# A change to a kernel

A Trainium2 kernel in raw Bass for eight cores. Each change is traced through the code before it is run; then its result is given, and at the end why.

## The reference

~~~python
import numpy as np
import jax
import jax.numpy as jnp
def _softmax(x, axis=-1):
    return jax.nn.softmax(x, axis=axis)
def _gelu(x):
    return jax.nn.gelu(x, approximate=True)
def _silu(x):
    return jax.nn.silu(x)
def _sigmoid(x):
    return jax.nn.sigmoid(x)
def _layernorm(x, axis=-1, eps=1e-5):
    m = jnp.mean(x, axis=axis, keepdims=True)
    v = jnp.var(x, axis=axis, keepdims=True)
    return (x - m) / jnp.sqrt(v + eps)
def _scatter_add(tgt, idx, src, axis=0):
    return tgt.at[idx].add(src)
def _segment_sum(src, seg, n):
    return jax.ops.segment_sum(src, seg, n)
kernel_name = 'mk_seq_postln_d1_jaxref_1024_14341f'
def setup_inputs(seed: int = 0):
    np.random.seed(seed)
    _w = jnp.asarray
    def _L0_attn_setup():
        import jax, jax.numpy as jnp
        import numpy as np
        B, S, H = (2, 8192, 1024)
        NUM_HEADS = 16
        HEAD_DIM = H // NUM_HEADS
        KERNEL = 7
        DILATION = 1
        SCALE = 1.0 / np.sqrt(HEAD_DIM)
        key = jax.random.key(seed)
        ks = jax.random.split(key, 9)
        init = 0.02
        return {'hidden_states': jax.random.normal(ks[0], (B, S, H), dtype=jnp.float32), 'w_q': jax.random.normal(ks[1], (H, H), dtype=jnp.float32) * init, 'b_q': jnp.zeros((H,), dtype=jnp.float32), 'w_k': jax.random.normal(ks[2], (H, H), dtype=jnp.float32) * init, 'b_k': jnp.zeros((H,), dtype=jnp.float32), 'w_v': jax.random.normal(ks[3], (H, H), dtype=jnp.float32) * init, 'b_v': jnp.zeros((H,), dtype=jnp.float32), 'w_o': jax.random.normal(ks[4], (H, H), dtype=jnp.float32) * init, 'b_o': jnp.zeros((H,), dtype=jnp.float32)}
    _L0_attn_in = _L0_attn_setup()
    def _L0_ffn_setup():
        import jax, jax.numpy as jnp
        import numpy as np
        B, T, C, E, K = (4, 4096, 1024, 8, 2)
        H = 4 * C
        key = jax.random.key(seed)
        ks = jax.random.split(key, 7)
        s = 0.02
        return {'x': jax.random.normal(ks[0], (B, T, C), jnp.float32), 'gate_w': jax.random.normal(ks[1], (C, E), jnp.float32) * s, 'gate_b': jnp.zeros((E,), jnp.float32), 'w1': jax.random.normal(ks[2], (E, C, H), jnp.float32) * s, 'b1': jnp.zeros((E, H), jnp.float32), 'w2': jax.random.normal(ks[3], (E, H, C), jnp.float32) * s, 'b2': jnp.zeros((E, C), jnp.float32)}
    _L0_ffn_in = _L0_ffn_setup()
    _d = {
        "L0_attn_hidden_states": _L0_attn_in["hidden_states"],
        "L0_attn_w_q": _L0_attn_in["w_q"],
        "L0_attn_b_q": _L0_attn_in["b_q"],
        "L0_attn_w_k": _L0_attn_in["w_k"],
        "L0_attn_b_k": _L0_attn_in["b_k"],
        "L0_attn_w_v": _L0_attn_in["w_v"],
        "L0_attn_b_v": _L0_attn_in["b_v"],
        "L0_attn_w_o": _L0_attn_in["w_o"],
        "L0_attn_b_o": _L0_attn_in["b_o"],
        "L0_ffn_gate_w": _L0_ffn_in["gate_w"],
        "L0_ffn_gate_b": _L0_ffn_in["gate_b"],
        "L0_ffn_w1": _L0_ffn_in["w1"],
        "L0_ffn_b1": _L0_ffn_in["b1"],
        "L0_ffn_w2": _L0_ffn_in["w2"],
        "L0_ffn_b2": _L0_ffn_in["b2"],
    }
    _x0 = _d["L0_attn_hidden_states"]
    _d["L0_attn_hidden_states"] = jax.random.normal(jax.random.fold_in(jax.random.key(seed), 1), (2, 8192, 1024), dtype=_x0.dtype)
    del _x0
    return _d
def reference(L0_attn_hidden_states, L0_attn_w_q, L0_attn_b_q, L0_attn_w_k, L0_attn_b_k, L0_attn_w_v, L0_attn_b_v, L0_attn_w_o, L0_attn_b_o, L0_ffn_gate_w, L0_ffn_gate_b, L0_ffn_w1, L0_ffn_b1, L0_ffn_w2, L0_ffn_b2):
    def _L0_attn_ref(hidden_states, w_q, b_q, w_k, b_k, w_v, b_v, w_o, b_o):
        import jax, jax.numpy as jnp
        import numpy as np
        B, S, H = (2, 8192, 1024)
        NUM_HEADS = 16
        HEAD_DIM = H // NUM_HEADS
        KERNEL = 7
        DILATION = 1
        SCALE = 1.0 / np.sqrt(HEAD_DIM)
        b, s, h = hidden_states.shape
        q = hidden_states @ w_q + b_q
        k = hidden_states @ w_k + b_k
        v = hidden_states @ w_v + b_v
        q = q.reshape(b, s, NUM_HEADS, HEAD_DIM).transpose(0, 2, 1, 3)
        k = k.reshape(b, s, NUM_HEADS, HEAD_DIM).transpose(0, 2, 1, 3)
        v = v.reshape(b, s, NUM_HEADS, HEAD_DIM).transpose(0, 2, 1, 3)
        offsets = (jnp.arange(KERNEL) - KERNEL // 2) * DILATION
        idx = jnp.arange(s)[:, None] + offsets[None, :]
        valid = (idx >= 0) & (idx < s)
        idx_c = jnp.clip(idx, 0, s - 1)
        k_win = k[:, :, idx_c, :]
        v_win = v[:, :, idx_c, :]
        scores = jnp.einsum('bhsd,bhskd->bhsk', q, k_win) * SCALE
        scores = jnp.where(valid[None, None], scores, -jnp.inf)
        attn = jax.nn.softmax(scores, axis=-1)
        out = jnp.einsum('bhsk,bhskd->bhsd', attn, v_win)
        out = out.transpose(0, 2, 1, 3).reshape(b, s, h)
        return out @ w_o + b_o
    def _L0_ffn_ref(x, gate_w, gate_b, w1, b1, w2, b2):
        import jax, jax.numpy as jnp
        import numpy as np
        B, T, C, E, K = (4, 4096, 1024, 8, 2)
        H = 4 * C
        b, t, c = x.shape
        e = gate_w.shape[1]
        xf = x.reshape(-1, c)
        n = xf.shape[0]
        logits = xf @ gate_w + gate_b
        top_w, top_i = jax.lax.top_k(logits, K)
        top_w = jax.nn.softmax(top_w, axis=-1)
        comb = jnp.zeros((n, e), xf.dtype).at[jnp.arange(n)[:, None], top_i].add(top_w)
        out = jnp.zeros_like(xf)
        for ei in range(e):
            h = jax.nn.relu(xf @ w1[ei] + b1[ei])
            y = h @ w2[ei] + b2[ei]
            out = out + comb[:, ei:ei + 1] * y
        return out.reshape(b, t, c)
    x = L0_attn_hidden_states
    x = _layernorm(x + _L0_attn_ref(x, L0_attn_w_q, L0_attn_b_q, L0_attn_w_k, L0_attn_b_k, L0_attn_w_v, L0_attn_b_v, L0_attn_w_o, L0_attn_b_o), axis=-1)
    x = _layernorm(x + _L0_ffn_ref(x, L0_ffn_gate_w, L0_ffn_gate_b, L0_ffn_w1, L0_ffn_b1, L0_ffn_w2, L0_ffn_b2), axis=-1)
    return x
~~~

## The kernel

This version passes the check below. Parts that the changes do not touch are left out, as marked.

~~~python
import numpy as np
from contextlib import ExitStack
import concourse.bass as bass
import concourse.mybir as mybir
from concourse.bass_utils import run_bass_kernel_spmd
from concourse.alu_op_type import AluOpType
F32 = mybir.dt.float32
BF16 = mybir.dt.bfloat16
I32 = mybir.dt.int32
AF = mybir.ActivationFunctionType
AX = mybir.AxisListType
SEQ = 8192
D = 1024
CORE_T = 2048
NE = 8
HF = 4096
NG = 4
# ... lines 18 to 27 left out
CAP = 576
ROWS = 2048
XROWS = NE * ROWS
DMA_SEMS = ("sSET", "sSETp", "sXB0", "sXB1", "sXB2", "sXB3", "sWQA", "sWQB", "sWKA", "sWKB",
# ... lines 32 to 38 stand in the diff
        self.nc = nc
        names = list(DMA_SEMS) + ["sPE", "sACT", "sDVE", "sPL"]
        self.h = {n: stack.enter_context(nc.semaphore(n)) for n in names}
# ... lines 42 to 45 left out
    def op(self, eng, fn, waits=(), inc=None, k=1):
        ev = None
        if inc is not None:
            self.v[inc] += k
            ev = (inc, self.v[inc])
        ws = tuple(w for w in waits if w is not None)
        self.q[eng].append((fn, ws, inc, k))
        return ev
    def flush(self, name):
        q = self.q
        self.q = {e: [] for e in ENGS}
        with self.nc.Block(name) as blk:
            for eng in ENGS:
# ... lines 59 to 61 left out
                def body(engobj, ops=ops, eng=eng):
                    for fn, waits, incname, k in ops:
# ... lines 64 to 72 left out
                            inst.then_inc(self.h[incname], k)
                getattr(blk, _DEC[eng])(body)
        for n in self.v:
# ... lines 76 to 99 stand in the diff
            lambda e: e.dma_start(
                w1b[g][:].rearrange("p (c n) -> p c n", c=8),
                w1_d.ap()[e_i, :, g * GCOLS:(g + 1) * GCOLS].rearrange("(c p) n -> p c n", p=128)),
            waits=[h_ev.get((e_i - 1, g * 8 + 7))], inc="sW1_%d" % g, k=16)
    def load_w2(e_i, g):
        w2_ev[(e_i, g)] = p.op(
            "pool",
            lambda e: e.dma_start(
                w2b[g][:].rearrange("p (c n) -> p c n", c=8),
# ... lines 109 to 156 stand in the diff
        wm = [w1_ev[(e_i, g)]]
        if j >= 2:
            wm.append(relu_ev[(e_i, j - 2)])
        else:
            wm += [xt_ev[(e_i, tt)] for tt in range(TT + 1)]
        for k in range(8):
            for n in range(2):
                last = p.op(
# ... lines 165 to 172 left out
        h_ev[(e_i, j)] = last
        relu_ev[(e_i, j)] = p.op(
            "act",
            lambda e: e.activation(
# ... lines 177 to 189 stand in the diff
            for fs in range(2):
                if t < TT:
                    out = pY[pb][:, fs * 512: fs * 512 + 512]
# ... lines 193 to 196 left out
                last = p.op(
# ... lines 198 to 200 left out
                        w2b[g][:, (j % 8) * D + fs * 512: (j % 8) * D + fs * 512 + 512],
                        start=(j == 0), stop=(j == 31)),
                    waits=w if fs == 0 else (),
# ... lines 204 to 259 stand in the diff
        sb3 = lambda n, s, d: S3.enter_context(nc.sbuf_tensor(name + "_" + n, s, d))
        NB = 4
        xl = [sb3("x%d" % i, [128, D], F32) for i in range(NB)]
# ... lines 263 to 267 left out
        xl_ev, ga_ev, gb_ev, r2_ev, ap_ev, so_ev = ({} for _ in range(6))
        def fetch(t):
            b, par = t % NB, t % 2
            w = [ap_ev.get(t - NB), r2_ev.get(t - NB)]
            xl_ev[t] = p.op("sp", lambda e: e.dma_start(xl[b][:], x1_d.ap()[t * 128: t * 128 + 128, :]),
                            waits=w + [xl_ev.get(t - 2)], inc="sXL%d" % par, k=16)
            ga_ev[t] = p.op("pool", lambda e: e.indirect_dma_start(
                ya[b][:], None, yd_d.ap(),
                bass.IndirectOffsetOnAxis(slot[:, 2 * t: 2 * t + 1], 0)),
                waits=w + [ga_ev.get(t - 2)], inc="sGA%d" % par, k=16)
            gb_ev[t] = p.op("pool", lambda e: e.indirect_dma_start(
                yb[b][:], None, yd_d.ap(),
                bass.IndirectOffsetOnAxis(slot[:, 2 * t + 1: 2 * t + 2], 0)),
                waits=[gb_ev.get(t - 2)], inc="sGB%d" % par, k=16)
        for t in range(3):
            fetch(t)
        for t in range(16):
            b, par, s0 = t % NB, t % 2, (t % NB) * 16
            r1 = p.op("dve", lambda e, b=b, t=t: e.scalar_tensor_tensor(
# ... lines 287 to 297 left out
            ln = p.op("act", lambda e, s0=s0: e.activation(
                st[:, s0 + 14: s0 + 15], st[:, s0 + 13: s0 + 14], AF.Ln, scale=1.0, bias=eps_ap),
                waits=[ag], inc="sACT")
            rs = p.op("act", lambda e, s0=s0: e.activation(
                st[:, s0 + 14: s0 + 15], st[:, s0 + 14: s0 + 15], AF.Exp, scale=-0.5),
                waits=[ln], inc="sACT")
            nm = p.op("dve", lambda e, s0=s0: e.scalar_tensor_tensor(
                st[:, s0 + 15: s0 + 16], st[:, s0 + 12: s0 + 13], -1.0, st[:, s0 + 14: s0 + 15],
                AluOpType.mult, AluOpType.mult), waits=[rs], inc="sDVE")
            ap_ev[t] = p.op("act", lambda e, b=b, par=par, s0=s0: e.activation(
                og[par][:], ya[b][:], AF.Identity, scale=st[:, s0 + 14: s0 + 15],
                bias=st[:, s0 + 15: s0 + 16]), waits=[nm, so_ev.get(t - 2)], inc="sACT")
            if t + 3 < 16:
                fetch(t + 3)
            so_ev[t] = p.op("sp", lambda e, par=par, t=t: e.dma_start(
                out_d.ap()[t * 128: t * 128 + 128, :], og[par][:]),
                waits=[ap_ev[t]], inc="sO%d" % par, k=16)
        p.op("sp", lambda e: e.nop(), waits=[("sO0", p.v["sO0"]), ("sO1", p.v["sO1"])])
# ... lines 316 to 324 stand in the diff
            sb4 = lambda n, s, d: S4.enter_context(nc.sbuf_tensor("g_" + n, s, d))
            ps4 = lambda n, s, d: S4.enter_context(nc.psum_tensor("g_" + n, s, d))
            sem = lambda n: S4.enter_context(nc.semaphore("g" + n))
# ... lines 328 to 334 left out
            b2f = sb4("b2f", [128, D], F32)
            b1 = sb4("b1", [128, 32], F32)
            cur = sb4("cur", [1, 4], I32)
            ys = sb4("ys", [128, D], F32)
# ... lines 339 to 341 left out
            fX, fW, fV, fP, fA, fD, fS, fC, fG = (sem(n) for n in ("X", "W", "V", "P", "A", "D", "S", "C", "G"))
            nc.vector.memset(xs[:], 0.0).then_inc(fD, 1)
            nc.vector.memset(ys[:], 0.0).then_inc(fD, 1)
            nc.sync.wait_ge(fD, 2)
            with nc.Fori(0, XROWS // 128) as z:
                nc.sync.dma_start(xg_d.ap()[bass.ds(z * 128, 128), :], xs[:]).then_inc(fX, 16)
                nc.sync.dma_start(yg_d.ap()[bass.ds(z * 128, 128), :], ys[:]).then_inc(fX, 16)
                nc.sync.wait_ge(fX, 32)
                nc.all_engine_barrier()
                nc.gpsimd.sem_clear(fX)
                nc.all_engine_barrier()
            for t in range(16):
                nc.gpsimd.dma_start(xs[:], v["x1_d"].ap()[t * 128:(t + 1) * 128, :]).then_inc(fG, 16)
                nc.gpsimd.wait_ge(fG, 16 + 48 * t)
                for k in range(2):
                    nc.gpsimd.indirect_dma_start(
                        xg_d.ap(), bass.IndirectOffsetOnAxis(v["slot"][:, 2 * t + k: 2 * t + k + 1], 0),
# ... lines 359 to 368 stand in the diff
            nc.all_engine_barrier()
            with nc.Fori(0, NE) as ex:
                nc.sync.dma_start(cur[0:1, 0:1], cnt_d.ap()[:, bass.ds(ex, 1)]).then_inc(fX, 16)
                nc.sync.wait_ge(fX, 16)
                nc.all_engine_barrier()
                nc.gpsimd.sem_clear(fX)
                nc.all_engine_barrier()
# ... lines 376 to 384 stand in the diff
                        nc.tensor.wait_ge(fX, 48)
                        for c in range(8):
                            tr = nc.tensor.transpose(pT[:, c * 128:(c + 1) * 128], xs[:, c * 128:(c + 1) * 128], id_bf[:])
                        tr.then_inc(fP, 1)
                        nc.scalar.wait_ge(fX, 48)
                        nc.scalar.wait_ge(fP, 1)
                        nc.scalar.copy(xT[:], pT[:]).then_inc(fA, 1)
                        for g in range(NG):
# ... lines 393 to 418 left out
                            for j in range(8):
                                nc.scalar.activation(
                                    hb[:, j * 128:(j + 1) * 128], pHg[:, j * 128:(j + 1) * 128], AF.Relu,
                                    bias=b1[:, g * 8 + j:g * 8 + j + 1], scale=1.0).then_inc(fA, 1)
# ... lines 423 to 444 left out
class Attn:
    def __init__(self, p, v, sb, ps):
# ... lines 447 to 452 left out
        self.pb = [sb("pb%d" % i, [128, D], BF16) for i in range(2)]
# ... lines 454 to 456 left out
        self.xr = [sb("xr%d" % i, [128, D], F32) for i in range(4)]
# ... lines 458 to 460 left out
        self.sm = [sb("sm%d" % i, [128, 16], F32) for i in range(2)]
        self.st = [sb("st%d" % i, [128, 20], F32) for i in range(4)]
        self.lgs = sb("lgs", [128, 16 * NE], F32)
# ... lines 464 to 470 stand in the diff
        self.pO = ps("pO", [128, 1024], F32)
        self.pj = [ps("pj%d" % i, [128, 512], F32) for i in range(2)]
# ... lines 473 to 479 left out
        self.rt_ev = None
# ... lines 481 to 500 left out
    def load_x(self, n):
        c, i, r, rows = self.tiles[n]
# ... lines 503 to 506 left out
    def x_trans(self, n):
        c, i, r, rows = self.tiles[n]
        b, k = n % 4, self.tr_bank()
        id_bf = self.v["id_bf"]
        for d in range(8):
            ev = self.p.op(
# ... lines 513 to 527 left out
    def qk(self, c, w, j):
# ... lines 529 to 532 left out
        for d in range(8):
            ev = self.p.op(
# ... lines 535 to 641 left out
    def o_trans(self, u):
# ... lines 643 to 660 left out
        src = self.tr[k][:].rearrange("p (d n) -> p d n", d=8)
        dst = self.oT[:].rearrange("p (d n) -> p d n", d=8)
        first = segs[0][0]
        last = segs[-1][0] + segs[-1][2] - 1
# ... lines 665 to 674 left out
    def value_bias(self):
        p, v = self.p, self.v
        for f in range(2):
            k = self.pj_bank()
            for part in range(2):
                for d in range(8):
                    ev = p.op(
# ... lines 682 to 699 left out
    def o_proj(self, t):
        p = self.p
        b, st = t % 4, self.st[t % 4]
        xr = self.xr[b]
# ... lines 704 to 706 left out
        for f in range(2):
            k = self.pj_bank()
            for d in range(8):
                ev = p.op(
# ... lines 711 to 716 left out
            a = self.pj_free[k] = p.op(
                "dve", lambda e, f=f, k=k: e.tensor_add(xr[:, f * 512: f * 512 + 512], self.pj[k][:],
                                                        xr[:, f * 512: f * 512 + 512]),
                waits=[ev, self.xa_ev[t]], inc="sDVE")
            bn.append(p.op("dve", lambda e, f=f: e.bn_stats(st[:, f * 6: f * 6 + 6],
                                                            xr[:, f * 512: f * 512 + 512]),
                           waits=[a, self.ap_ev.get(t - 4)], inc="sDVE"))
        self.bn_ev[t] = bn[1]
    def norm(self, t, cast):
        p = self.p
        b, st = t % 4, self.st[t % 4]
        xr = self.xr[b]
        ag = p.op("dve", lambda e: e.bn_aggr(st[:, 12:14], st[:, 0:12]), waits=[self.bn_ev[t]], inc="sDVE")
        ln = p.op("act", lambda e: e.activation(st[:, 14:15], st[:, 13:14], AF.Ln, scale=1.0, bias=self.v["eps"]),
                  waits=[ag], inc="sACT")
        rs = p.op("act", lambda e: e.activation(st[:, 14:15], st[:, 14:15], AF.Exp, scale=-0.5),
                  waits=[ln], inc="sACT")
        nm = p.op("dve", lambda e: e.scalar_tensor_tensor(
            st[:, 15:16], st[:, 12:13], -1.0, st[:, 14:15], AluOpType.mult, AluOpType.mult),
            waits=[rs], inc="sDVE")
# ... lines 737 to 745 stand in the diff
            inc="sDVE" if cast == "dve" else "sPL")
    def gate(self, t):
        p = self.p
        k = self.tr_bank()
        for d in range(8):
            ev = p.op(
# ... lines 752 to 757 left out
        self.x1_ev[t] = self.tr_free[k] = p.op(
            "act", lambda e, k=k: e.copy(x1T[:], self.tr[k][:]), waits=[ev, self.g_pe.get(t - 2)], inc="sACT")
    def logits(self, t):
# ... lines 761 to 763 left out
        for d in range(8):
            ev = p.op(
# ... lines 766 to 774 left out
    def route_masks(self, t0, n):
        p = self.p
        dv = lambda fn, w: p.op("dve", fn, waits=w, inc="sDVE")
# ... lines 778 to 780 left out
        rs = [self.rs[:, i * 4: i * 4 + n] for i in range(6)]
# ... lines 782 to 791 left out
        e = dv(lambda e: e.scalar_tensor_tensor(rw[2], rw[1], self.v["neg"], lg, AluOpType.mult, AluOpType.add), [e])
# ... lines 793 to 816 left out
    def route_slots(self, t0, n):
        p = self.p
        dv = lambda fn, w: p.op("dve", fn, waits=w, inc="sDVE")
        g3 = lambda ap: ap.rearrange("p (g e) -> p g e", e=NE)
        rw = [g3(self.rw[:, i * 32: i * 32 + n * NE]) for i in range(8)]
        rs = [self.rs[:, i * 4: i * 4 + n] for i in range(6)]
        sl = self.v["slot"][:].rearrange("p (t k) -> p t k", k=2)
# ... lines 824 to 827 left out
        s_ev = dv(lambda e: e.reduce_max(sl[:, t0:t0 + n, 1], rw[7], axis=AX.X), [e, f])
        for t in range(t0, t0 + n):
            for q in range(2):
                self.sc_ev[t] = p.op(
# ... lines 832 to 835 left out
                    waits=[s_ev, self.cb_ev[t], self.v["z_done"][0]], inc="sSC%d" % (t % 8), k=16)
        for g in range(n):
            self.ms_ev = dv(lambda e, g=g: e.tensor_add(self.msum[:], self.msum[:],
                                                        self.msk[:, (t0 + g) * NE:(t0 + g + 1) * NE]),
                            [self.rp_ev, self.ms_ev])
        d_ev = dv(lambda e: e.tensor_sub(rs[2], rs[1], rs[0]), [self.mk_ev])
        x_ev = p.op("act", lambda e: e.activation(rs[3], rs[2], AF.Exp), waits=[d_ev], inc="sACT")
# ... lines 843 to 853 stand in the diff
                 waits=[ev, self.rt_ev], inc="sDVE")
        p.op("dve", lambda e: e.tensor_copy(cnts[:, 0:8], self.rw[:, 0:8]), waits=[f], inc="sDVE")
# ... lines 856 to 867 stand in the diff
    wA = v["wA"]
    def load_w(key, i, src, sem, c0, c1):
        w_ev[key] = p.op("pool", lambda e: e.dma_start(
            wA[i][:].rearrange("p (c n) -> p c n", c=8)[:, :, c0:c1],
            src.ap().rearrange("(c p) n -> p c n", p=128)[:, :, c0:c1]), inc=sem, k=16)
    a.ms_ev = p.op("dve", lambda e: e.tensor_scalar(a.msum[:], v["consts"][:, 12:20], 1.0 / 128, None, AluOpType.mult),
                   waits=[v["ev_setup"]], inc="sDVE")
    a.rt_ev = None
# ... lines 876 to 902 left out
    for c, w0, s0, s1 in ((1, 1, 0, 2), (2, 0, 3, 6), (3, 0, 7, 10), (4, 0, 11, 14)):
# ... lines 904 to 981 left out
    p.op("pool", lambda e: e.nop(), waits=[("sSC%d" % i, p.v["sSC%d" % i]) for i in range(8)])
    p.op("sp", lambda e: e.nop(), waits=[("sX1S%d" % i, p.v["sX1S%d" % i]) for i in range(4)])
    p.flush("attention")
def zero_lists(p, v, waits):
    z = p.op("dve", lambda e: e.memset(v["zz"][:], 0.0), inc="sDVE")
    for ex in range(NE):
        zdst = v["xg_d"].ap()[ex * ROWS: ex * ROWS + CAP, :].rearrange("r n -> (r n)").rearrange(
            "(p r c) -> p r c", p=128, c=512)
        ev = p.op("sp", lambda e, zdst=zdst: e.dma_start(
# ... lines 991 to 996 stand in the diff
    wq_d = nc.dram_tensor("wq", [D, D], F32, kind="ExternalInput")
    wk_d = nc.dram_tensor("wk", [D, D], F32, kind="ExternalInput")
    wv_d = nc.dram_tensor("wv", [D, D], F32, kind="ExternalInput")
    wo_d = nc.dram_tensor("wo", [D, D], F32, kind="ExternalInput")
    w1_d = nc.dram_tensor("w1", [NE, D, HF], F32, kind="ExternalInput")
    w2_d = nc.dram_tensor("w2", [NE, HF, D], F32, kind="ExternalInput")
# ... lines 1003 to 1006 left out
    bo_d = nc.dram_tensor("bo", [1, D], F32, kind="ExternalInput")
    gb_d = nc.dram_tensor("gb", [1, NE], F32, kind="ExternalInput")
# ... lines 1009 to 1019 stand in the diff
    with ExitStack() as S0:
# ... lines 1021 to 1034 stand in the diff
            with ExitStack() as SA:
                sb = lambda n, s, d: SA.enter_context(nc.sbuf_tensor("a_" + n, s, d))
                ps = lambda n, s, d: SA.enter_context(nc.psum_tensor("a_" + n, s, d))
# ... lines 1038 to 1051 left out
                for dst, src in ((id_bf[:], ident_d.ap()), (gwb[:], gw_d.ap()), (rt[:], rt_d.ap())):
                    ev_setup_p = p.op("pool", lambda e, dst=dst, src=src: e.dma_start(dst, src),
                                      inc="sSETp", k=16)
# ... lines 1055 to 1060 stand in the diff
                e2 = p.op("dve", lambda e: e.tensor_sub(bvr[:], bv[:], r8(bvw[0])[:, :, 0]), waits=[e1], inc="sDVE")
                bvw_ev = p.op("dve", lambda e: e.tensor_copy(r8(bvw[1]), bc8(bvr[:])), waits=[e2], inc="sDVE")
# ... lines 1063 to 1069 stand in the diff
    return nc
def _make_masks(chunk):
    i = np.arange(128)[:, None]
# ... lines 1073 to 1075 left out
    last = band & ((w <= 60) | (i < 64)) if chunk == 3 else band
    return np.concatenate([np.where(m, 0.0, NEG) for m in (first, band, last)], axis=1).astype(np.float32)
def kernel(L0_attn_hidden_states, L0_attn_w_q, L0_attn_b_q, L0_attn_w_k, L0_attn_b_k,
           L0_attn_w_v, L0_attn_b_v, L0_attn_w_o, L0_attn_b_o, L0_ffn_gate_w,
           L0_ffn_gate_b, L0_ffn_w1, L0_ffn_b1, L0_ffn_w2, L0_ffn_b2):
    f32 = np.float32
    arr = lambda a: np.ascontiguousarray(np.asarray(a, dtype=f32))
    x = arr(L0_attn_hidden_states).reshape(16384, D)
# ... lines 1084 to 1090 stand in the diff
    consts[:, 12:20] = np.arange(8) * float(ROWS)
    rt = np.ones((128, 256), dtype=f32)
    rt[:, 0:128] = np.triu(rt[:, 0:128], 1)
# ... lines 1094 to 1102 left out
    for c in range(8):
        batch, chunk = c // 4, c % 4
        r0 = batch * SEQ + chunk * CORE_T
# ... lines 1106 to 1119 left out
~~~

## The check

Each version is built for the chip and then run in the instruction-level simulator with its race detector on. The run must end, and the outputs must be finite and agree with the reference within bounds. A version can fail by a data race, a semaphore race, a deadlock, NaN or inf, wrong values, a read of memory that it has not written, or a refusal by the build. The simulator fills memory that was never written with NaN and refuses most reads of bytes that still belong to an earlier tile. The race detector takes semaphore waits and drains, with what follows from them, as order. Queue order serves between TensorE's matmuls and transposes, except in the row-tile case below; on another engine it does not order a compute instruction's write after an earlier compute instruction's read, whatever the distance. It also counts as data races, when nothing orders them, two engines on one PSUM bank and 32-partition quadrant, reads included; two matmuls from different row tiles of one tiling mode into one bank and quadrant; and two Pool instructions in which different Q7 cores both read or both write the same 16 partitions, the cores being counted from each operand's start partition. A wait on an engine's compute instruction covers its earlier compute instructions. Most reads of SBUF or PSUM bytes last written under another tensor's name are refused, padding included.

## Change 1, to the kernel above

~~~diff
--- before.py
+++ after.py
@@ -32,7 +32,8 @@
             "sWV", "sWO", "sXR0", "sXR1", "sXR2", "sXR3", "sZ",
             "sX1S0", "sX1S1", "sX1S2", "sX1S3", "sSC0", "sSC1", "sSC2", "sSC3", "sSC4", "sSC5", "sSC6", "sSC7",
             "sW1_0", "sW1_1", "sW1_2", "sW1_3", "sW2_0", "sW2_1", "sW2_2", "sW2_3",
-            "sXG", "sB2", "sYS0", "sYS1", "sXL0", "sXL1", "sGA0", "sGA1", "sGB0", "sGB1",
+            "sXG", "sB2", "sYS0", "sYS1", "sYS2", "sYS3", "sYS4", "sG0", "sG1", "sG2", "sG3", "sG4",
+            "sLI", "sLS", "sLL", "sXL0", "sXL1", "sGA0", "sGA1", "sGB0", "sGB1",
             "sO0", "sO1")
 class Prog:
     def __init__(self, nc, stack):
@@ -76,24 +77,35 @@
             if n not in DMA_SEMS:
                 self.floor[n] = self.v[n]
 def emit_experts(nc, p, S2, v, w1_ev):
-    w1_d, w2_d, b2_d, xg_d, yd_d = v["w1_d"], v["w2_d"], v["b2_d"], v["xg_d"], v["yd_d"]
-    id_bf, b1pc = v["id_bf"], v["b1pc"]
+    w1_d, w2_d, b2_d, xg_d, out_d, l_d = v["w1_d"], v["w2_d"], v["b2_d"], v["xg_d"], v["out_d"], v["l_d"]
+    id_bf, b1pc, eps = v["id_bf"], v["b1pc"], v["eps"]
     HC = CAP // 2
     sb2 = lambda n, s, d: S2.enter_context(nc.sbuf_tensor("m_" + n, s, d))
     ps2 = lambda n, s, d: S2.enter_context(nc.psum_tensor("m_" + n, s, d))
+    TT = CAP // 128
+    REM = CAP - TT * 128
     w1b = v["wA"]
     w2b = [sb2("w2b%d" % i, [128, 8 * D], BF16) for i in range(NG)]
     hT = sb2("hT", [128, 32 * CAP], BF16)
-    xgs = sb2("xgs", [128, 5 * D], BF16)
+    xgs = sb2("xgs", [128, TT * D + 512], BF16)
     xgT = sb2("xgT", [128, 8 * CAP], BF16)
-    ysb = [sb2("ysb%d" % i, [128, D], F32) for i in range(2)]
+    zb = [sb2("z%d" % i, [128, D if i < TT else 512], F32) for i in range(TT + 1)]
     b2f = sb2("b2f", [128, D], F32)
-    b2h = sb2("b2h", [128, 512], F32)
+    lst = sb2("lst", [128, NE * (TT + 1) * 4], I32)
+    oms = sb2("oms", [128, NE * (TT + 1)], F32)
+    rix = sb2("rix", [128, NE], I32)
+    fst = sb2("fst", [128, (TT + 1) * 20], F32)
     pH = [ps2("pH%d" % i, [128, 1024], F32) for i in range(2)]
     pY = [ps2("pY%d" % i, [128, 1024], F32) for i in range(2)]
-    TT = CAP // 128
-    REM = CAP - TT * 128
-    w2_ev, h_ev, relu_ev, y_ev, xg_ev, xt_ev, ev_ev, st_ev, b2_ev, tr_ev = ({} for _ in range(10))
+    lst4 = lst[:].rearrange("p (e t n) -> p e t n", e=NE, t=TT + 1)
+    lsf4 = lst[:].bitcast(F32).rearrange("p (e t n) -> p e t n", e=NE, t=TT + 1)
+    w2_ev, h_ev, relu_ev, y_ev, xg_ev, xt_ev, b2_ev, tr_ev = ({} for _ in range(8))
+    g_ev, mix_ev, z_ev, ms_ev, ap_ev, st_ev = ({} for _ in range(6))
+    limits = {}
+    def limit(e, n):
+        if n not in limits:
+            limits[n] = e.to_reg(n)
+        return limits[n]
     def load_w1(e_i, g):
         w1_ev[(e_i, g)] = p.op(
             "pool",
@@ -109,48 +121,131 @@
                 w2_d.ap()[e_i, g * GCOLS:(g + 1) * GCOLS, :].rearrange("(c p) n -> p c n", p=128)),
             waits=[y_ev.get((e_i - 1, TT, g))], inc="sW2_%d" % g, k=16)
     def load_xg(e_i):
-        prev = [tr_ev.get((e_i - 1, TT))]
         p.op("sp",
              lambda e: e.dma_start(
                  xgs[:, 0:TT * D].rearrange("p (t n) -> p t n", t=TT),
                  xg_d.ap()[e_i * ROWS: e_i * ROWS + TT * 128, :].rearrange("(t p) n -> p t n", p=128)),
-             waits=prev, inc="sXG", k=16)
-        xg_ev[e_i] = p.op(
-            "sp",
-            lambda e: e.dma_start(
-                xgs[0:REM, TT * D:(TT + 1) * D],
-                xg_d.ap()[e_i * ROWS + TT * 128: e_i * ROWS + CAP, :]),
-            waits=(), inc="sXG", k=16)
+             waits=[tr_ev.get((e_i - 1, TT))], inc="sXG", k=16)
+        for h in range(2):
+            xg_ev[e_i] = p.op(
+                "sp",
+                lambda e, h=h: e.dma_start(
+                    xgs[h * 64: h * 64 + REM, TT * D: TT * D + 512],
+                    xg_d.ap()[e_i * ROWS + TT * 128: e_i * ROWS + CAP, h * 512: h * 512 + 512]),
+                waits=(), inc="sXG", k=16)
     def load_b2(e_i):
-        pv = [ev_ev.get((e_i - 1, TT))]
-        row = b2_d.ap()[e_i:e_i + 1, :]
-        p.op("sp", lambda e: e.dma_start(b2f[:], row.to_broadcast([128, D])),
-             waits=pv, inc="sB2", k=16)
-        for q in range(2):
-            b2_ev[e_i] = p.op(
-                "sp",
-                lambda e, q=q: e.dma_start(b2h[q * 64:(q + 1) * 64, :],
-                                           row[:, q * 512:(q + 1) * 512].to_broadcast([64, 512])),
-                waits=(), inc="sB2", k=16)
+        b2_ev[e_i] = p.op("sp", lambda e: e.dma_start(b2f[:], b2_d.ap()[e_i:e_i + 1, :].to_broadcast([128, D])),
+                          waits=[mix_ev.get((e_i - 1, i)) for i in (TT, TT - 1)], inc="sB2", k=16)
+    def scatter_lists():
+        for t in range(16):
+            for k in range(2):
+                ev = p.op("pool", lambda e, t=t, k=k: e.indirect_dma_start(
+                    l_d.ap(), bass.IndirectOffsetOnAxis(v["slot"][:, 2 * t + k: 2 * t + k + 1], 0),
+                    v["rec"][:, (2 * t + k) * 4: (2 * t + k) * 4 + 4], None),
+                    waits=[("sLI", p.v["sLI"])], inc="sLS", k=16)
+        return ev
+    def load_lists(scattered):
+        for e_i in range(NE):
+            p.op("sp", lambda e, e_i=e_i: e.dma_start(
+                lst4[:, e_i, 0:TT, :],
+                l_d.ap()[e_i * ROWS: e_i * ROWS + TT * 128, :].rearrange("(t p) n -> p t n", p=128)),
+                waits=[scattered], inc="sLL", k=16)
+            for h in range(2):
+                ev = p.op("sp", lambda e, e_i=e_i, h=h: e.dma_start(
+                    lst4[h * 64: h * 64 + REM, e_i, TT, :],
+                    l_d.ap()[e_i * ROWS + TT * 128: e_i * ROWS + CAP, :]), waits=(), inc="sLL", k=16)
+        o = p.op("dve", lambda e: e.tensor_scalar(
+            oms[:].rearrange("p (e t) -> p e t", e=NE), lsf4[:, :, :, 2], -1.0, 1.0, AluOpType.mult, AluOpType.add),
+            waits=[ev], inc="sDVE")
+        r = p.op("dve", lambda e: e.tensor_scalar(
+            rix[:], lst4[:, :, TT, 0], 2.0, v["half"], AluOpType.mult, AluOpType.add),
+            waits=[ev], inc="sDVE")
+        return [ev, r, o, zero_ev]
+    def index(e_i, t):
+        if t < TT:
+            return out_d.ap(), lst4[:, e_i, t, 0:1], CORE_T - 1
+        return out_d.ap().rearrange("r (h n) -> (r h) n", h=2), rix[:, e_i: e_i + 1], 2 * CORE_T - 1
+    def fetch(e_i, t):
+        src, ix, top = index(e_i, t)
+        g_ev[(e_i, t)] = p.op(
+            "pool", lambda e: e.indirect_dma_start(
+                zb[t][:], None, src, bass.IndirectOffsetOnAxis(ix, 0), bounds_check=limit(e, top), oob_is_err=False),
+            waits=lists + [st_ev.get((e_i - 1, i)) for i in range(TT + 1)], inc="sG%d" % t, k=16)
+    def store(e_i, t):
+        dst, ix, top = index(e_i, t)
+        st_ev[(e_i, t)] = p.op(
+            "pool", lambda e: e.indirect_dma_start(
+                dst, bass.IndirectOffsetOnAxis(ix, 0), zb[t][:], None, bounds_check=limit(e, top), oob_is_err=False),
+            waits=[ap_ev[(e_i, t)]], inc="sYS%d" % t, k=16)
+    def mix(e_i, t):
+        z = zb[t]
+        parts = [(0, 128, 0, D)] if t < TT else [(h * 64, h * 64 + 64, h * 512, h * 512 + 512) for h in range(2)]
+        for r0, r1, c0, c1 in parts:
+            w = lsf4[r0:r1, e_i, t, 1:2]
+            mix_ev[(e_i, t)] = p.op(
+                "dve", lambda e, w=w, r0=r0, r1=r1, c0=c0, c1=c1: e.scalar_tensor_tensor(
+                    z[r0:r1, 0:c1 - c0], b2f[r0:r1, c0:c1], w, z[r0:r1, 0:c1 - c0], AluOpType.mult, AluOpType.add),
+                waits=[g_ev[(e_i, t)], b2_ev[e_i]], inc="sDVE")
+    def add_y(e_i, t):
+        z, pb, n = zb[t], pY[t % 2], D if t < TT else 512
+        c = lambda i, k=1, r0=0, r1=128: fst[r0:r1, t * 20 + i: t * 20 + i + k]
+        w, s = lsf4[:, e_i, t, 1:2], lsf4[:, e_i, t, 2:3]
+        dv = lambda fn, waits: p.op("dve", fn, waits=waits, inc="sDVE")
+        a = z_ev[(e_i, t)] = dv(lambda e: e.scalar_tensor_tensor(z[:], pb[:, 0:n], w, z[:], AluOpType.mult, AluOpType.add),
+                                [y_ev[(e_i, t, NG - 1)], mix_ev[(e_i, t)]])
+        for q in range(n // 512):
+            b = dv(lambda e, q=q: e.bn_stats(c(6 * q, 6), z[:, q * 512: q * 512 + 512]),
+                   [a, ap_ev.get((e_i - 1, t))])
+        m = dv(lambda e: e.bn_aggr(c(12, 2), c(0, 6 * (n // 512))), [b])
+        if t < TT:
+            ms_ev[(e_i, t)] = dv(lambda e: e.scalar_tensor_tensor(
+                c(16), c(12), -1.0, s, AluOpType.mult, AluOpType.mult), [m])
+        else:
+            x1 = dv(lambda e: e.tensor_copy(c(6, 2, 0, 64), c(12, 2, 64, 128)), [m])
+            x2 = dv(lambda e: e.tensor_copy(c(6, 2, 64, 128), c(12, 2, 0, 64)), [m])
+            s2 = dv(lambda e: e.tensor_add(c(8, 2), c(12, 2), c(6, 2)), [x1, x2])
+            d1 = dv(lambda e: e.tensor_sub(c(10), c(12), c(6)), [x1, x2])
+            d2 = dv(lambda e: e.scalar_tensor_tensor(c(11), c(10), 0.5, c(10), AluOpType.mult, AluOpType.mult), [d1])
+            dv(lambda e: e.tensor_add(c(13), c(9), c(11)), [s2, d2])
+            ms_ev[(e_i, t)] = dv(lambda e: e.scalar_tensor_tensor(
+                c(16), c(8), -0.5, s, AluOpType.mult, AluOpType.mult), [s2])
+    def finish(e_i, t):
+        z = zb[t]
+        c = lambda i: fst[:, t * 20 + i: t * 20 + i + 1]
+        s, o = lsf4[:, e_i, t, 2:3], oms[:, e_i * (TT + 1) + t: e_i * (TT + 1) + t + 1]
+        ac = lambda fn, waits: p.op("act", fn, waits=waits, inc="sACT")
+        l = ac(lambda e: e.activation(c(14), c(13), AF.Ln, scale=1.0 if t < TT else 0.5, bias=eps), [ms_ev[(e_i, t)]])
+        r = ac(lambda e: e.activation(c(14), c(14), AF.Exp, scale=-0.5), [l])
+        k = ac(lambda e: e.activation(c(15), c(14), AF.Identity, scale=s, bias=o), [r])
+        b = ac(lambda e: e.activation(c(17), c(16), AF.Identity, scale=c(15)), [k])
+        ap_ev[(e_i, t)] = ac(lambda e: e.activation(z[:], z[:], AF.Identity, scale=c(15), bias=c(17)), [b])
     def gather_T(e_i, tt):
         rows = 128 if tt < TT else REM
-        bank = pH[tt % 2][:, 0:512].bitcast(BF16)
+        bank = pH[tt % 2][:].bitcast(BF16)
         wt = [xg_ev[e_i], xt_ev.get((e_i, tt - 2))]
         if tt < 2:
             wt += [relu_ev.get((e_i - 1, 30 + tt)), h_ev.get((e_i - 1, 31))]
         for c in range(8):
+            if tt < TT:
+                src, idn, o = xgs[:, tt * D + c * 128: tt * D + c * 128 + 128], id_bf[:], c * 128
+            else:
+                h = c // 4
+                src = xgs[h * 64: h * 64 + 64, TT * D + (c % 4) * 128: TT * D + (c % 4) * 128 + 128]
+                idn = id_bf[h * 64: h * 64 + 64, h * 64: h * 64 + 64]
+                o = h * D + (c % 4) * 128
             last = p.op(
                 "pe",
-                lambda e, c=c: e.transpose(bank[:, c * 128: c * 128 + rows],
-                                           xgs[0:rows, tt * D + c * 128: tt * D + c * 128 + 128],
-                                           id_bf[0:rows, 0:rows]),
+                lambda e, src=src, idn=idn, o=o: e.transpose(bank[:, o: o + rows], src, idn),
                 waits=wt if c == 0 else (), inc="sPE" if c == 7 else None)
         tr_ev[(e_i, tt)] = last
+        dst = xgT[:].rearrange("p (c n) -> p c n", c=8)[:, :, tt * 128: tt * 128 + rows]
+        if tt < TT:
+            got = bank[:, 0:D].rearrange("p (c n) -> p c n", c=8)
+        else:
+            dst = dst.rearrange("p (h c) n -> p h c n", h=2)
+            got = bank.rearrange("p (h c n) -> p h c n", h=2, c=8)[:, :, 0:4, 0:rows]
         xt_ev[(e_i, tt)] = p.op(
-            "dve",
-            lambda e: e.tensor_copy(
-                xgT[:].rearrange("p (c n) -> p c n", c=8)[:, :, tt * 128: tt * 128 + rows],
-                bank.rearrange("p (c n) -> p c n", c=8)[:, :, 0:rows]),
+            "dve", lambda e: e.tensor_copy(dst, got),
             waits=[last, h_ev.get((e_i - 1, 31))], inc="sDVE")
     def up(e_i, j):
         g, b = j // 8, j % 2
@@ -177,13 +272,11 @@
                 hT[:, j * CAP:(j + 1) * CAP].rearrange("p (n c) -> p n c", n=2),
                 pH[b][:].rearrange("p (n c) -> p n c", n=2)[:, :, 0:HC],
                 AF.Relu, bias=b1pc[:, e_i * 32 + j: e_i * 32 + j + 1], scale=1.0),
-            waits=[last, y_ev.get((e_i - 1, TT, 3))], inc="sACT")
+            waits=[last, y_ev.get((e_i - 1, TT, NG - 1))], inc="sACT")
     def down(e_i, t):
         pb = t % 2
-        n_ev = 5 * e_i + t
-        ys = n_ev % 2
         wm = [relu_ev[(e_i, 31)],
-              ev_ev.get((e_i, t - 2)) if t >= 2 else ev_ev.get((e_i - 1, TT if t == 0 else TT - 1))]
+              z_ev.get((e_i, t - 2)) if t >= 2 else z_ev.get((e_i - 1, TT if t == 0 else TT - 1))]
         for j in range(32):
             g = j // 8
             w = (wm if j == 0 else []) + ([w2_ev[(e_i, g)]] if j % 8 == 0 else [])
@@ -204,56 +297,57 @@
                     inc="sPE" if (fs == 1 and j % 8 == 7) else None)
             if j % 8 == 7:
                 y_ev[(e_i, t, g)] = last
-        wd = [last, b2_ev[e_i], st_ev.get(n_ev - 2)]
-        if t < TT:
-            ev_ev[(e_i, t)] = p.op(
-                "dve",
-                lambda e: e.tensor_add(ysb[ys][:], pY[pb][:], b2f[:]),
-                waits=wd, inc="sDVE")
-            st_ev[n_ev] = p.op(
-                "sp",
-                lambda e: e.dma_start(
-                    yd_d.ap()[e_i * CAP + t * 128: e_i * CAP + t * 128 + 128, :], ysb[ys][:]),
-                waits=[ev_ev[(e_i, t)]], inc="sYS%d" % ys, k=16)
-        else:
-            ev_ev[(e_i, t)] = p.op(
-                "dve",
-                lambda e: e.tensor_add(ysb[ys][:, 0:512], pY[pb][:, 0:512], b2h[:]),
-                waits=wd, inc="sDVE")
-            for q in range(2):
-                st_ev[n_ev] = p.op(
-                    "sp",
-                    lambda e, q=q: e.dma_start(
-                        yd_d.ap()[e_i * CAP + TT * 128:(e_i + 1) * CAP, q * 512:(q + 1) * 512],
-                        ysb[ys][q * 64:(q + 1) * 64, 0:512]),
-                    waits=[ev_ev[(e_i, t)]], inc="sYS%d" % ys, k=16)
     load_xg(0)
     load_b2(0)
     for g in range(NG):
         if (0, g) not in w1_ev:
             load_w1(0, g)
-    for g in range(NG):
-        load_w2(0, g)
     for tt in range(TT + 1):
         gather_T(0, tt)
+    for z in zb:
+        zero_ev = p.op("dve", lambda e, z=z: e.memset(z[:], 0.0), inc="sDVE")
+    lists = None
     for e_i in range(NE):
         nxt = e_i + 1 < NE
         if nxt:
             load_xg(e_i + 1)
         for j in range(32):
             up(e_i, j)
-        if nxt:
-            for g in range(NG):
-                load_w1(e_i + 1, g)
+            if j == 3:
+                if e_i == 0:
+                    scattered = scatter_lists()
+                    load_w2(0, 0)
+                    load_w2(0, 1)
+                    lists = load_lists(scattered)
+                else:
+                    finish(e_i - 1, TT)
+                    store(e_i - 1, TT)
+                    load_w2(e_i, 1)
+                for t in range(TT + 1):
+                    fetch(e_i, t)
+                load_w2(e_i, 2)
+                load_w2(e_i, 3)
+            if nxt and j % 8 == 7:
+                load_w1(e_i + 1, j // 8)
         for t in range(TT + 1):
+            mix(e_i, t)
+        for t in range(TT):
             down(e_i, t)
+            add_y(e_i, t)
+            finish(e_i, t)
+            store(e_i, t)
             if nxt:
                 gather_T(e_i + 1, t)
         if nxt:
             load_b2(e_i + 1)
-            for g in range(NG):
-                load_w2(e_i + 1, g)
-    p.op("sp", lambda e: e.nop(), waits=[("sYS0", p.v["sYS0"]), ("sYS1", p.v["sYS1"])])
+        down(e_i, TT)
+        add_y(e_i, TT)
+        if nxt:
+            gather_T(e_i + 1, TT)
+            load_w2(e_i + 1, 0)
+    finish(NE - 1, TT)
+    store(NE - 1, TT)
+    p.op("pool", lambda e: e.nop(), waits=[("sYS%d" % i, p.v["sYS%d" % i]) for i in range(TT + 1)])
     p.flush("experts")
 def emit_combine(nc, p, x1_d, yd_d, out_d, slot, cw, scr, consts, name):
     with ExitStack() as S3:
@@ -316,9 +410,8 @@
         p.flush(name)
 def emit_general(nc, p, v):
     w1_d, w2_d, b2_d, b1_d = v["w1_d"], v["w2_d"], v["b2_d"], v["b1pc_d"]
-    xg_d, yd_d, yg_d, cnts, id_bf, cnt_d = (v[n] for n in ("xg_d", "yd_d", "yg_d", "cnts", "id_bf", "cnt_d"))
+    xg_d, yg_d, cnts, id_bf, cnt_d = (v[n] for n in ("xg_d", "yg_d", "cnts", "id_bf", "cnt_d"))
     why = "a count of at most ROWS tokens"
-    base = CAP // 128 * 128
     most = nc.values_load(cnts[0:1, 8:9], min_val=0, max_val=ROWS, skip_runtime_bounds_check_because=why)
     with nc.If(most > CAP):
         with ExitStack() as S4:
@@ -359,10 +452,7 @@
                         xs[:], None).then_inc(fG, 16)
                 nc.gpsimd.wait_ge(fG, 48 + 48 * t)
             nc.sync.dma_start(cnt_d.ap(), cnts[0:1, 0:NE]).then_inc(fX, 16)
-            for e_i in range(NE):
-                nc.sync.dma_start(yg_d.ap()[e_i * ROWS: e_i * ROWS + CAP, :],
-                                  yd_d.ap()[e_i * CAP:(e_i + 1) * CAP, :]).then_inc(fX, 16)
-            nc.sync.wait_ge(fX, 16 + 16 * NE)
+            nc.sync.wait_ge(fX, 16)
             nc.all_engine_barrier()
             for f in (fX, fD):
                 nc.gpsimd.sem_clear(f)
@@ -376,9 +466,9 @@
                 n_e = nc.values_load(cur[0:1, 0:1], min_val=0, max_val=ROWS,
                                      skip_runtime_bounds_check_because=why)
                 nc.all_engine_barrier()
-                with nc.If(n_e > CAP):
-                    with nc.Fori(0, (ROWS - base) // 128) as i:
-                        r0 = ex * ROWS + i * 128 + base
+                with nc.If(n_e > 0):
+                    with nc.Fori(0, ROWS // 128) as i:
+                        r0 = ex * ROWS + i * 128
                         nc.sync.dma_start(xs[:], xg_d.ap()[bass.ds(r0, 128), :]).then_inc(fX, 16)
                         nc.sync.dma_start(b2f[:], b2_d.ap()[bass.ds(ex, 1), :].to_broadcast([128, D])).then_inc(fX, 16)
                         nc.sync.dma_start(b1[:], b1_d.ap()[:, bass.ds(ex * 32, 32)]).then_inc(fX, 16)
@@ -464,7 +554,6 @@
         self.rw = sb("rw", [128, 8 * 32], F32)
         self.rs = sb("rs", [128, 6 * 4], F32)
         self.rank8 = sb("rank8", [128, 32], F32)
-        self.slf = sb("slf", [128, 32], F32)
         self.msk = sb("msk", [128, 16 * NE], BF16)
         self.msum = sb("msum", [128, NE], BF16)
         self.pS = ps("pS", [128, 1024], F32)
@@ -737,9 +826,10 @@
         self.ap_ev[t] = p.op(
             "act", lambda e: e.activation(xr[:], xr[:], AF.Identity, scale=st[:, 14:15], bias=st[:, 15:16]),
             waits=[nm], inc="sACT")
-        self.xs_ev[t] = p.op(
-            "sp", lambda e: e.dma_start(self.v["x1_d"].ap()[t * 128: t * 128 + 128, :], xr[:]),
-            waits=[self.ap_ev[t]], inc="sX1S%d" % b, k=16)
+        for dst in (self.v["x1_d"], self.v["out_d"]):
+            self.xs_ev[t] = p.op(
+                "sp", lambda e, dst=dst: e.dma_start(dst.ap()[t * 128: t * 128 + 128, :], xr[:]),
+                waits=[self.ap_ev[t]], inc="sX1S%d" % b, k=16)
         self.cb_ev[t] = p.op(
             cast, lambda e: e.tensor_copy(self.x1b[t % 8][:], xr[:]),
             waits=[self.ap_ev[t], self.sc_ev.get(t - 8), self.x1_pe.get(t - 8)],
@@ -843,11 +933,16 @@
         c3 = self.v["cw"][:].rearrange("p (t k) -> p t k", k=2)
         e = dv(lambda e: e.tensor_single_scalar(rs[4], rs[3], 1.0, AluOpType.add), [x_ev])
         c_ev = dv(lambda e: e.reciprocal(c3[:, t0:t0 + n, 0], rs[4]), [e])
-        self.rt_ev = dv(lambda e: e.tensor_mul(c3[:, t0:t0 + n, 1], rs[3], c3[:, t0:t0 + n, 0]), [c_ev])
+        self.rt_ev = c_ev = dv(lambda e: e.tensor_mul(c3[:, t0:t0 + n, 1], rs[3], c3[:, t0:t0 + n, 0]), [c_ev])
+        rec = self.v["rec"][:].bitcast(F32).rearrange("p (t k n) -> p t k n", k=2, n=4)[:, t0:t0 + n]
+        s0, s1 = sl[:, t0:t0 + n, 0], sl[:, t0:t0 + n, 1]
+        dv(lambda e: e.tensor_copy(rec[:, :, :, 1], c3[:, t0:t0 + n]), [c_ev])
+        dv(lambda e: e.tensor_tensor(rec[:, :, 0, 2], s0, s1, AluOpType.is_gt), [s_ev])
+        dv(lambda e: e.tensor_tensor(rec[:, :, 1, 2], s0, s1, AluOpType.is_lt), [s_ev])
     def counts(self):
         p = self.p
         k = self.pj_bank()
-        cnts, cslot = self.v["cnts"], self.v["cslot"]
+        cnts = self.v["cnts"]
         ev = p.op("pe", lambda e: e.matmul(self.pj[k][:, 0:8], self.v["rt"][:, 128:256], self.msum[:],
                                            start=True, stop=True), waits=[self.ms_ev, self.pj_free[k]], inc="sPE")
         f = p.op("dve", lambda e: e.tensor_sub(self.rw[:, 0:8], self.pj[k][:, 0:8], self.v["consts"][:, 12:20]),
@@ -856,12 +951,6 @@
         c = p.op("dve", lambda e: e.reduce_max(self.rs[:, 0:1], self.rw[:, 0:8], axis=AX.X),
                  waits=[f], inc="sDVE")
         p.op("dve", lambda e: e.tensor_copy(cnts[:, 8:9], self.rs[:, 0:1]), waits=[c], inc="sDVE")
-        c = p.op("dve", lambda e: e.scalar_tensor_tensor(
-            self.slf[:], self.rank8[:], float(ROWS - CAP), self.v["slot"][:], AluOpType.mult, AluOpType.add),
-            waits=[self.rt_ev], inc="sDVE")
-        p.op("dve", lambda e: e.tensor_scalar(
-            cslot[:], self.slf[:], -8.0 * (ROWS - CAP), float(NE * CAP - 1),
-            AluOpType.add, AluOpType.min), waits=[c], inc="sDVE")
 def emit_attention(p, v, sb, ps):
     a = Attn(p, v, sb, ps)
     w_ev = v["w_ev"]
@@ -991,6 +1080,15 @@
             zdst, v["zz"][:].unsqueeze(1).to_broadcast([128, CAP * D // 65536, 512])),
             waits=[z] + waits, inc="sZ", k=16)
     v["z_done"].append(ev)
+    f = p.op("dve", lambda e: e.memset(v["far"][:], 1 << 20), inc="sDVE")
+    for ex in range(NE):
+        ev = p.op("sp", lambda e, ex=ex: e.dma_start(
+            v["l_d"].ap()[ex * ROWS: ex * ROWS + 640, :].rearrange("(p r) n -> p (r n)", p=128), v["far"][:]),
+            waits=[f], inc="sLI", k=16)
+    rec = v["rec"][:].rearrange("p (t k n) -> p t k n", k=2, n=4)
+    m = p.op("dve", lambda e: e.memset(v["rec"][:], 0), inc="sDVE")
+    for k in range(2):
+        p.op("dve", lambda e, k=k: e.tensor_copy(rec[:, :, k, 0], v["tokf"]), waits=[m], inc="sDVE")
 def build_nc():
     nc = bass.Bass("TRN2", target_bir_lowering=False)
     xh_d = nc.dram_tensor("xh", [CORE_T + 6, D], F32, kind="ExternalInput")
@@ -1009,11 +1107,11 @@
     b2_d = nc.dram_tensor("b2", [NE, D], F32, kind="ExternalInput")
     rt_d = nc.dram_tensor("rt", [128, 256], F32, kind="ExternalInput")
     masks_d = nc.dram_tensor("masks", [128, 3 * 64], F32, kind="ExternalInput")
-    consts_d = nc.dram_tensor("consts", [128, 24], F32, kind="ExternalInput")
+    consts_d = nc.dram_tensor("consts", [128, 44], F32, kind="ExternalInput")
     ident_d = nc.dram_tensor("ident", [128, 128], F32, kind="ExternalInput")
     out_d = nc.dram_tensor("out", [CORE_T, D], F32, kind="ExternalOutput")
     xg_d = nc.dram_tensor("xg", [XROWS, D], BF16)
-    yd_d = nc.dram_tensor("yd", [NE * CAP, D], F32)
+    l_d = nc.dram_tensor("ld", [XROWS, 4], I32)
     yg_d = nc.dram_tensor("yg", [XROWS, D], F32)
     x1_d = nc.dram_tensor("x1d", [CORE_T, D], F32)
     cnt_d = nc.dram_tensor("cntd", [1, NE], I32)
@@ -1021,14 +1119,14 @@
         sbp = lambda n, s, d: S0.enter_context(nc.sbuf_tensor("s_" + n, s, d))
         p = Prog(nc, S0)
         id_bf = sbp("id_bf", [128, 128], BF16)
-        consts = sbp("consts", [128, 24], F32)
+        consts = sbp("consts", [128, 44], F32)
         b1pc = sbp("b1pc", [128, NE * 32], F32)
         slot = sbp("slot", [128, 32], I32)
-        cslot = sbp("cslot", [128, 32], I32)
+        rec = sbp("rec", [128, 128], I32)
         cw = sbp("cw", [128, 32], F32)
         cnts = sbp("cnts", [128, 16], I32)
         scr = sbp("scr", [128, 16], F32)
-        eps, neg = consts[:, 0:1], consts[:, 1:2]
+        eps, neg, tokf, half = consts[:, 0:1], consts[:, 1:2], consts[:, 24:40], consts[:, 40:41]
         w_ev, w1_ev = {}, {}
         with ExitStack() as SW:
             wA = [SW.enter_context(nc.sbuf_tensor("s_wA%d" % i, [128, 8 * D], BF16)) for i in range(4)]
@@ -1055,6 +1153,7 @@
                 bvr = sb("bvr", [128, 8], F32)
                 bvw = [sb("bvw%d" % i, [128, D], BF16) for i in range(2)]
                 z_done = []
+                far = sb("far", [128, 20], I32)
                 bc8 = lambda ap: ap.unsqueeze(2).to_broadcast([128, 8, 128])
                 r8 = lambda t: t[:].rearrange("p (d n) -> p d n", d=8)
                 e1 = p.op("dve", lambda e: e.tensor_copy(r8(bvw[0]), bc8(bv[:])), waits=[ev_setup], inc="sDVE")
@@ -1063,7 +1162,6 @@
                 emit_attention(p, locals(), sb, ps)
             with ExitStack() as S2:
                 emit_experts(nc, p, S2, locals(), w1_ev)
-        emit_combine(nc, p, x1_d, yd_d, out_d, cslot, cw, scr, consts, "cmb")
         emit_general(nc, p, locals())
         p.op("sp", lambda e: e.nop(), waits=[("sO0", p.v["sO0"]), ("sO1", p.v["sO1"])])
         p.flush("fin")
@@ -1084,7 +1182,9 @@
     gw_r = arr(arr(L0_ffn_gate_w).reshape(8, 128, 8).transpose(1, 0, 2).reshape(128, 64))
     b1_pc = arr(arr(L0_ffn_b1).reshape(8, 32, 128).transpose(2, 0, 1).reshape(128, 256))
     heads = lambda a: arr(a.reshape(-1, 8, 2, 64).transpose(0, 2, 1, 3).reshape(-1, D))
-    consts = np.zeros((128, 24), dtype=f32)
+    consts = np.zeros((128, 44), dtype=f32)
+    consts[:, 24:40] = np.arange(16)[None, :] * 128 + np.arange(128)[:, None]
+    consts[:, 40] = np.arange(128) // 64
     consts[:, 0] = 1e-5
     consts[:, 1] = NEG
     consts[:, 4:12] = 8.0 - np.arange(8)
~~~

### Trace

1. The diff, hunk by hunk.
- New DMA semaphores `sYS2..4`, `sG0..4`, `sLI`, `sLS`, `sLL`.
- `emit_experts` tensors: `xgs` shrinks, `ysb` and `b2h` go; `zb[0..4]`, `lst`, `oms`, `rix`, `fst` come.
- `load_xg` loads the 64-row remainder as two halves. New: `scatter_lists`, `load_lists`, `fetch`, `store`, `mix`, `add_y`, `finish`. `gather_T` uses both banks of `pH[0]` for tt = 4.
- `relu` wait: 3 becomes `NG - 1`. `down` waits on `z_ev`.
- The `yd_d` store goes and the main loop is reordered.
- `emit_general` recomputes all rows; `slf` and `cslot` go.
- `norm` also stores to `out_d` on `sX1S`.
- `route_slots` writes `rec` fields 1 and 2; `zero_lists` fills `l_d`, clears `rec` and writes field 0.
- `consts` grows to 44 columns; `far` is added; the `emit_combine` call goes.

2. `zero_lists`, on the DVE. `tensor_copy(rec[:, :, k, 0], v["tokf"])` has `waits=[m]` only, and `tokf` is `consts[:, 24:40]`. Two other printed readers of setup data carry `ev_setup`: `a.ms_ev` and `e1`. Is the DMA into `consts` ordered before this read? `e1` and `a.ms_ev` are queued on the DVE with the wait on `ev_setup`, and `e1` is queued before `emit_attention` begins. `zero_lists` takes `v["z_done"]` and `v["zz"]` and is not called in any printed line of `build_nc`. The call is left out. For any call inside `emit_attention`, the DVE has already passed the wait of `e1`, which covers the read. `far` is 20 words, and 640 × 4 / 128 = 20, so the shapes agree.

3. `rec` writes in `route_slots`. Fields 1 and 2 are disjoint from field 0 but overwrite the memset. The copy waits on `c_ev` and the compares on `s_ev`, both DVE events. A wait covers earlier DVE instructions, and the scatter in the same function uses `z_done[0]`, so `zero_lists` was traced first and the memset is covered. The pool reads `rec` in the next block. The three writes increment `sDVE`, and the block end lies between them and the read.

4. `l_d`. The scatters wait `("sLI", 128)`. Destinations are the unique slots. 32 scatters bring `sLS` to 512, and `load_lists` waits on that total. 24 loads give `sLL` = 384, again waited in full. Rows read end at 576, inside the 640 filled. `oms` and `rix` wait on the last load. `lists` holds `r`, `o` and `zero_ev`, and every `fetch` waits on them. The padding rows carry index 1<<20, beyond the bounds 2047 and 4095, so they are skipped. Their weight is the bit pattern 0x00100000, a tiny finite float, and `zb` starts at zero. `oms` there is about 1, so padding rows stay finite.

5. Order of `out_d` updates. `fetch(e, t)` waits on all five `st_ev` of expert e−1; `store(e-1, TT)` is traced at j == 3 before the fetches, so that key exists. One expert's rows are distinct tokens. The flag is 1 for the larger slot, the later expert, so the layer norm is applied on the second visit. On the first visit scale = 0·rstd + 1 and bias = 0. On the second, scale = rstd and bias = −mean·rstd. Each `sG` and `sYS` has one DMA in flight per expert. The write of `fetch` into `zb[t]` follows the store that read it.

6. `add_y`, t < 4. `a` waits on `y_ev` and `mix_ev`; `bn_stats` waits on `a` and the previous `ap_ev`; `m` waits on the last `b`; `ms_ev` waits on `m`. In `finish`, `l` reads `c(13)`, written by `m`, and waits on `ms_ev`, whose own wait on `m` makes that write complete. The ACT chain `l, r, k, b, ap` waits link by link.

7. `add_y`, t = 4. The DVE sequence is `m, x1, x2, s2, d1, d2`, then the add into `c(13)`, then `ms_ev`.
- `x1` and `x2` write `c(6,2)` in opposite halves and wait on `m`. With n = 512, `bn_aggr` read only `c(0,6)`.
- `s2` and `d1` read `c(12,2)` and `c(6,2)` after `[x1, x2]`.
- `dv(lambda e: e.tensor_add(c(13), c(9), c(11)), [s2, d2])` overwrites `c(13)`, which `x1`, `x2` and `s2` read. The waits on `s2` and `d2` order that write after the reads.
- Its event is discarded, and `ms_ev` waits on `[s2]` only. Is the read of `c(13)` by `l` ordered? `l` waits on `ms_ev`, which is the next DVE increment. A wait on an engine's compute instruction covers its earlier compute instructions, so it is.
- Arithmetic: variance = (v1+v2)/2 + (m1−m2)²/4. The code forms v1+v2+0.5·d², and `scale=0.5` gives exactly that. Mean = 0.5·`c(8)`, as in `c(16)`.

8. Reuse of `fst` columns 80–99. `finish(e, 4)` is traced at j == 3 of expert e+1, before `add_y(e+1, 4)`, whose `bn_stats` waits on `ap_ev[(e,4)]`; later writes chain from it. `c(16)` follows `s2`, which is in that chain.

9. `mix`. For t = 4, h = 1, `b2f[64:128, 512:1024]`, `w` and `z[64:128]` all start at partition 64. The two halves are disjoint, and the last event covers the first. `load_b2(e+1)` waits on `mix_ev` of t = 4 and 3. `sB2` has one DMA per expert.

10. `gather_T`. For tt = 4 the row tiles at partitions 0 and 64 write bf16 offsets 0–447 (bank 0) and 1024–1471 (bank 1), so they share no bank. It waits on `xt_ev[(e,2)]`, the last reader of bank 0. Bank 1 was last read by relu 30, waited for at tt = 0. `up` for j < 2 waits on all `xt_ev`. `load_xg(e+1)` waits on `tr_ev[(e,4)]`, and `sXG` is waited at multiples of 48. `gather_T(e+1, 4)` now stands after `down(e, 4)`, before the next `up`.

11. `pY`. `down(e,t)` waits on `z_ev[(e,t-2)]`; t = 0 waits on the previous t = 4 (`pY[0]`), t = 1 on the previous t = 3 (`pY[1]`). These match `t % 2`.

12. Cycles. On the pool queue for expert 0: the scatters, W2 0 and 1, the fetches waiting on `lists`, then W2 2 and 3, then `load_w1(1,0)` waiting on `h_ev[(0,7)]`. SP issues `load_xg(1)` (waits `tr_ev[(0,4)]`) and then the list loads. The DVE runs `o` and `r` after the `xt` copies. `finish(e-1,4)` sits behind relu 3 on ACT and needs only `ms_ev`, traced earlier. `load_w2(e,g)` waits on `y_ev[(e-1,4,g)]`. No wait points forward in trace order.

13. `norm`. Two DMAs share `sX1S b`, and `xs_ev` keeps the total of both. The reload wait is left out. The closing wait uses `p.v`.

14. Space per partition in the expert phase: `wA` 65536, `w2b` 65536, `hT` 36864, `xgT` 9216, `xgs` 9216, `zb` 18432, `b2f` 4096, `lst` 640, `oms` 160, `rix` 32, `fst` 400, which makes 210128. Persistent: 256 + 176 + 1024 + 128 + 512 + 128 + 64 + 64 = 2352. The total is 212480 bytes. The Trainium skill page "SBUF — State Buffer" gives about 208 KiB usable, 212992 bytes. That leaves a few hundred bytes; 32-byte rounding of `consts` takes 16 of them. It fits narrowly.

15. `limit` caches a register from `e.to_reg`, used only on pool inside this block. After the removal of the combine call, the final wait on `sO0` and `sO1` reads 0 unless the general path runs, which it does only if a count exceeds 576 against a mean of 512.

16. Weighing. No printed line shows a certain fault. The open risks are the narrow space margin, the builder's treatment of `bounds_check` registers, and the unprinted call of `zero_lists`. The riskiest new access is the gather from `out_d` after the previous expert's scatters, closed by `[st_ev.get((e_i - 1, i)) for i in range(TT + 1)]`. The forecast is a pass.

Verdict before the run: it passes the check (chance of passing: 57 in 100).

### Result

The version passed the check. It also gave the right result on a Trainium2 chip.

## Why change 1 passed

A near version produced NaN or inf:

~~~text
NonfiniteError: m_z3 has 31744 nan elements, 24.21875%
~~~

From that version to this one:

~~~diff
--- before.py
+++ after.py
@@ -161,5 +161,5 @@
             rix[:], lst4[:, :, TT, 0], 2.0, v["half"], AluOpType.mult, AluOpType.add),
             waits=[ev], inc="sDVE")
-        return [ev, r, o]
+        return [ev, r, o, zero_ev]
     def index(e_i, t):
         if t < TT:
@@ -305,4 +305,6 @@
     for tt in range(TT + 1):
         gather_T(0, tt)
+    for z in zb:
+        zero_ev = p.op("dve", lambda e, z=z: e.memset(z[:], 0.0), inc="sDVE")
     lists = None
     for e_i in range(NE):
~~~

The weak place is the padding rows of `zb`. `zero_lists` fills the first 640 rows of each expert's part of `l_d` with `1 << 20`, and `scatter_lists` overwrites only the occupied slots. An unoccupied row carries an index above 2047, and `fetch` runs with `bounds_check=limit(e, top), oob_is_err=False`, so the gather does not fill that row with token data. `mix` and `add_y` still read all 128 partitions of `z` and update it in place.

The deciding rule comes from the check: memory never written holds NaN. The change meets it with `e.memset(z[:], 0.0)` over every `zb` tile, and with `zero_ev` in the list returned by `load_lists`, which every `fetch` waits on. `zero_ev` is the last of the five memsets, and a wait on a DVE instruction covers the earlier ones.

The near version lacks both lines. Its message gives 31744 NaN elements in `m_z3`: 31744 / 1024 = 31 whole rows of 128, or 24.21875%. `zb[3]` holds list rows 384 to 511, so likely expert 0 had 481 tokens and 31 rows were skipped. The message does not name the instruction or the expert.

`store` uses the same index and bound, so those rows likely never reach `out_d`. The near version on the chip: not run.

The trace in hindsight. Step 4 decided it: padding rows are skipped, "`zb` starts at zero", and every `fetch` waits on `zero_ev`. No step on the padding rows is found false, but step 15 is wrong on one point. Step 15 ties the final wait on `sO0` and `sO1` to whether the general path runs; its threshold is `p.v["sO0"]`, a number fixed when the kernel is built, and the end of `emit_general` is not printed. The counts hold: `sLI` 128, `sLS` 512, `sLL` 384, and 210128 + 2352 = 212480 bytes.

Step 16 named the gather from `out_d` as riskiest; the near version's run shows the skipped rows were the place that broke.

Step 2 rested on the unprinted call of `zero_lists`, step 3 on the unprinted part of `flush`, step 13 on the unprinted reload wait, and step 15 on a guess about expert counts. The pass settles the three open doubts for these inputs: the space fits, the `limit` registers build and run, and the `tokf` read raised no race.

To carry over. When a change adds an indirect gather with `oob_is_err=False` into a new tile that later instructions read across all partitions, check that the skipped rows are written first under that tile's name and that the gather waits on that write.
